# Earlier cross-attention tail and routing in the loop schedule, with the slot scatter cut into four parts

A Trainium2 kernel in raw Bass, reviewed for correctness before it was run.

## The reference

~~~python
import numpy as np
import jax
import jax.numpy as jnp
def _softmax(x, axis=-1):
    return jax.nn.softmax(x, axis=axis)
def _gelu(x):
    return jax.nn.gelu(x, approximate=True)
def _silu(x):
    return jax.nn.silu(x)
def _sigmoid(x):
    return jax.nn.sigmoid(x)
def _layernorm(x, axis=-1, eps=1e-05):
    m = jnp.mean(x, axis=axis, keepdims=True)
    v = jnp.var(x, axis=axis, keepdims=True)
    return (x - m) / jnp.sqrt(v + eps)
def _scatter_add(tgt, idx, src, axis=0):
    return tgt.at[idx].add(src)
def _segment_sum(src, seg, n):
    return jax.ops.segment_sum(src, seg, n)
kernel_name = 'mk_decoder_postln_d1_seqx_r8_ddc8bf'
def setup_inputs(seed: int=0):
    np.random.seed(seed)
    _w = jnp.asarray
    def _rec_inputs():
        import jax
        import jax.numpy as jnp
        _rk = jax.random.key(seed)
        x = -0.0002928 + 1 * jax.random.normal(jax.random.fold_in(_rk, 1), (4, 512, 128), jnp.float32)
        _lenS = 512 - jax.random.randint(jax.random.fold_in(_rk, 7), (4,), 0, max(1, 512 // 4) + 1, jnp.int32)
        _lenS2 = 77 - jax.random.randint(jax.random.fold_in(_rk, 8), (4,), 0, max(1, 77 // 4) + 1, jnp.int32)
        _ctx_1024P = jax.random.normal(jax.random.fold_in(_rk, 11), (4, 16, 128), jnp.float32)
        _ctx_1024c = jax.random.dirichlet(jax.random.fold_in(_rk, 511), 0.3 * jnp.ones((16,), jnp.float32), (4, 77))
        _ctx_1024t = jnp.einsum('bsk,bkd->bsd', _ctx_1024c, _ctx_1024P)
        _ctx_1024t = _ctx_1024t * jax.lax.rsqrt(jnp.mean(jnp.square(_ctx_1024t)) + 1e-12) * 0.953939
        ctx_1024 = -1.39393e-06 + 0.999914 * (_ctx_1024t + 0.3 * jax.random.normal(jax.random.fold_in(_rk, 611), (4, 77, 128), jnp.float32))
        return (x, ctx_1024)
    x, ctx_1024 = _rec_inputs()
    def _L0_attn_setup():
        import jax, jax.numpy as jnp
        import numpy as np
        import math
        B, S, DIM, HEADS = (2, 256, 128, 16)
        def _alibi_slopes(n_heads):
            def pow2_slopes(n):
                start = 2 ** (-2 ** (-(math.log2(n) - 3)))
                return [start * start ** i for i in range(n)]
            if math.log2(n_heads).is_integer():
                slopes = pow2_slopes(n_heads)
            else:
                closest = 2 ** math.floor(math.log2(n_heads))
                slopes = pow2_slopes(closest)
                slopes += pow2_slopes(2 * closest)[0::2][:n_heads - closest]
            return np.asarray(slopes, dtype=np.float32).reshape(n_heads, 1, 1)
        key = jax.random.key(seed)
        k1, k2, k3 = jax.random.split(key, 3)
        x = jax.random.normal(k1, (B, S, DIM), dtype=jnp.float32)
        W_qkv = jax.random.normal(k2, (3 * DIM, DIM), dtype=jnp.float32) * 0.02
        W_o = jax.random.normal(k3, (DIM, DIM), dtype=jnp.float32) * 0.02
        return {'x': x, 'W_qkv': W_qkv, 'W_o': W_o}
    _L0_attn_all = _L0_attn_setup()
    _L0_attn_in = {k: v for k, v in _L0_attn_all.items() if k in ('W_qkv', 'W_o')}
    del _L0_attn_all
    def _L0_xattn_setup():
        import jax, jax.numpy as jnp
        import numpy as np
        D_MODEL = 128
        NUM_HEADS = 16
        D_K = D_MODEL // NUM_HEADS
        def _split_heads(x, B):
            return x.reshape(B, -1, NUM_HEADS, D_K).transpose(0, 2, 1, 3)
        key = jax.random.key(seed)
        ks = jax.random.split(key, 11)
        B, S = (2, 256)
        s = 1.0 / np.sqrt(D_MODEL)
        inp = {'Q': jax.random.normal(ks[0], (B, S, D_MODEL), jnp.float32), 'K': jax.random.normal(ks[1], (B, S, D_MODEL), jnp.float32), 'V': jax.random.normal(ks[2], (B, S, D_MODEL), jnp.float32), 'Wq': jax.random.normal(ks[3], (D_MODEL, D_MODEL), jnp.float32) * s, 'bq': jnp.zeros((D_MODEL,), jnp.float32), 'Wk': jax.random.normal(ks[4], (D_MODEL, D_MODEL), jnp.float32) * s, 'bk': jnp.zeros((D_MODEL,), jnp.float32), 'Wv': jax.random.normal(ks[5], (D_MODEL, D_MODEL), jnp.float32) * s, 'bv': jnp.zeros((D_MODEL,), jnp.float32), 'Wo': jax.random.normal(ks[6], (D_MODEL, D_MODEL), jnp.float32) * s, 'bo': jnp.zeros((D_MODEL,), jnp.float32)}
        return inp
    _L0_xattn_all = _L0_xattn_setup()
    _L0_xattn_in = {k: v for k, v in _L0_xattn_all.items() if k in ('Wq', 'bq', 'Wk', 'bk', 'Wv', 'bv', 'Wo', 'bo')}
    del _L0_xattn_all
    def _L0_ffn_setup():
        import jax, jax.numpy as jnp
        import numpy as np
        E = 8
        TOP_K = 2
        B, S, D = (2, 512, 128)
        H = 512
        CAPACITY = 256
        def _moe(x, Wg, W1, b1, W2, b2):
            b, s, d = x.shape
            xf = x.reshape(b * s, d)
            logits = xf.astype(jnp.float32) @ Wg.astype(jnp.float32)
            probs = jax.nn.softmax(logits, axis=-1)
            vals, idx = jax.lax.top_k(probs, TOP_K)
            w = vals / (jnp.sum(vals, axis=-1, keepdims=True) + 1e-09)
            counts = jnp.zeros((E,), dtype=jnp.int32)
            combine = jnp.zeros((b * s, E), dtype=jnp.float32)
            for k in range(TOP_K):
                oh = jax.nn.one_hot(idx[:, k], E, dtype=jnp.int32)
                pos = jnp.cumsum(oh, axis=0) - 1 + counts[None, :]
                keep = (oh == 1) & (pos < CAPACITY)
                counts = counts + jnp.sum(keep.astype(jnp.int32), axis=0)
                combine = combine + w[:, k][:, None] * keep.astype(jnp.float32)
            out = jnp.zeros_like(xf)
            for e in range(E):
                h = jax.nn.gelu(xf @ W1[e] + b1[e])
                ye = h @ W2[e] + b2[e]
                out = out + combine[:, e][:, None].astype(xf.dtype) * ye
            return out.reshape(b, s, d)
        key = jax.random.key(seed)
        k0, k1, k2, k3 = jax.random.split(key, 4)
        return {'x': jax.random.normal(k0, (B, S, D), dtype=jnp.float32), 'Wg': jax.random.normal(k1, (D, E), dtype=jnp.float32) * 0.02, 'W1': jax.random.normal(k2, (E, D, H), dtype=jnp.float32) * 0.02, 'b1': jnp.zeros((E, H), dtype=jnp.float32), 'W2': jax.random.normal(k3, (E, H, D), dtype=jnp.float32) * 0.02, 'b2': jnp.zeros((E, D), dtype=jnp.float32)}
    _L0_ffn_all = _L0_ffn_setup()
    _L0_ffn_in = {k: v for k, v in _L0_ffn_all.items() if k in ('Wg', 'W1', 'b1', 'W2', 'b2')}
    del _L0_ffn_all
    return {'x': x, 'ctx_1024': ctx_1024, 'L0_attn_W_qkv': _L0_attn_in['W_qkv'], 'L0_attn_W_o': _L0_attn_in['W_o'], 'L0_xattn_Wq': _L0_xattn_in['Wq'], 'L0_xattn_bq': _L0_xattn_in['bq'], 'L0_xattn_Wk': _L0_xattn_in['Wk'], 'L0_xattn_bk': _L0_xattn_in['bk'], 'L0_xattn_Wv': _L0_xattn_in['Wv'], 'L0_xattn_bv': _L0_xattn_in['bv'], 'L0_xattn_Wo': _L0_xattn_in['Wo'], 'L0_xattn_bo': _L0_xattn_in['bo'], 'L0_ffn_Wg': _L0_ffn_in['Wg'], 'L0_ffn_W1': _L0_ffn_in['W1'], 'L0_ffn_b1': _L0_ffn_in['b1'], 'L0_ffn_W2': _L0_ffn_in['W2'], 'L0_ffn_b2': _L0_ffn_in['b2']}
def reference(x, ctx_1024, L0_attn_W_qkv, L0_attn_W_o, L0_xattn_Wq, L0_xattn_bq, L0_xattn_Wk, L0_xattn_bk, L0_xattn_Wv, L0_xattn_bv, L0_xattn_Wo, L0_xattn_bo, L0_ffn_Wg, L0_ffn_W1, L0_ffn_b1, L0_ffn_W2, L0_ffn_b2):
    import jax
    import jax.numpy as jnp
    def _L0_attn_ref(x, W_qkv, W_o):
        import jax, jax.numpy as jnp
        import numpy as np
        import math
        B, S, DIM, HEADS = (2, 256, 128, 16)
        def _alibi_slopes(n_heads):
            def pow2_slopes(n):
                start = 2 ** (-2 ** (-(math.log2(n) - 3)))
                return [start * start ** i for i in range(n)]
            if math.log2(n_heads).is_integer():
                slopes = pow2_slopes(n_heads)
            else:
                closest = 2 ** math.floor(math.log2(n_heads))
                slopes = pow2_slopes(closest)
                slopes += pow2_slopes(2 * closest)[0::2][:n_heads - closest]
            return np.asarray(slopes, dtype=np.float32).reshape(n_heads, 1, 1)
        b, s, d = x.shape
        h = HEADS
        hd = d // h
        scale = hd ** (-0.5)
        qkv = x @ W_qkv.T
        q, k, v = jnp.split(qkv, 3, axis=-1)
        q = q.reshape(b, s, h, hd).transpose(0, 2, 1, 3)
        k = k.reshape(b, s, h, hd).transpose(0, 2, 1, 3)
        v = v.reshape(b, s, h, hd).transpose(0, 2, 1, 3)
        scores = jnp.einsum('bhqd,bhkd->bhqk', q, k) * scale
        pos = jnp.arange(s)
        rel = (pos[None, :] - pos[:, None]).astype(scores.dtype)
        slopes = jnp.asarray(_alibi_slopes(h))
        scores = scores - slopes * rel
        causal_mask = pos[None, :] > pos[:, None]
        scores = jnp.where(causal_mask, jnp.finfo(scores.dtype).min, scores)
        weights = jax.nn.softmax(scores, axis=-1)
        out = jnp.einsum('bhqk,bhkd->bhqd', weights, v)
        out = out.transpose(0, 2, 1, 3).reshape(b, s, d)
        return out @ W_o.T
    def _L0_xattn_ref(Q, K, V, Wq, bq, Wk, bk, Wv, bv, Wo, bo):
        import jax, jax.numpy as jnp
        import numpy as np
        D_MODEL = 128
        NUM_HEADS = 16
        D_K = D_MODEL // NUM_HEADS
        def _split_heads(x, B):
            return x.reshape(B, -1, NUM_HEADS, D_K).transpose(0, 2, 1, 3)
        B, S, _ = Q.shape
        q = _split_heads(Q @ Wq.T + bq, B)
        k = _split_heads(K @ Wk.T + bk, B)
        v = _split_heads(V @ Wv.T + bv, B)
        scale = 1.0 / jnp.sqrt(jnp.asarray(D_K, q.dtype))
        scores = jnp.einsum('bhqd,bhkd->bhqk', q, k) * scale
        attn = jax.nn.softmax(scores, axis=-1)
        ctx = jnp.einsum('bhqk,bhkd->bhqd', attn, v)
        ctx = ctx.transpose(0, 2, 1, 3).reshape(B, S, D_MODEL)
        out = ctx @ Wo.T + bo
        return out
    def _L0_ffn_ref(x, Wg, W1, b1, W2, b2):
        import jax, jax.numpy as jnp
        import numpy as np
        E = 8
        TOP_K = 2
        B, S, D = (2, 512, 128)
        H = 512
        CAPACITY = 256
        def _moe(x, Wg, W1, b1, W2, b2):
            b, s, d = x.shape
            xf = x.reshape(b * s, d)
            logits = xf.astype(jnp.float32) @ Wg.astype(jnp.float32)
            probs = jax.nn.softmax(logits, axis=-1)
            vals, idx = jax.lax.top_k(probs, TOP_K)
            w = vals / (jnp.sum(vals, axis=-1, keepdims=True) + 1e-09)
            counts = jnp.zeros((E,), dtype=jnp.int32)
            combine = jnp.zeros((b * s, E), dtype=jnp.float32)
            for k in range(TOP_K):
                oh = jax.nn.one_hot(idx[:, k], E, dtype=jnp.int32)
                pos = jnp.cumsum(oh, axis=0) - 1 + counts[None, :]
                keep = (oh == 1) & (pos < CAPACITY)
                counts = counts + jnp.sum(keep.astype(jnp.int32), axis=0)
                combine = combine + w[:, k][:, None] * keep.astype(jnp.float32)
            out = jnp.zeros_like(xf)
            for e in range(E):
                h = jax.nn.gelu(xf @ W1[e] + b1[e])
                ye = h @ W2[e] + b2[e]
                out = out + combine[:, e][:, None].astype(xf.dtype) * ye
            return out.reshape(b, s, d)
        return _moe(x, Wg, W1, b1, W2, b2)
    x = _layernorm(x + _L0_attn_ref(x, L0_attn_W_qkv, L0_attn_W_o), axis=-1)
    x = _layernorm(x + _L0_xattn_ref(x, ctx_1024, ctx_1024, L0_xattn_Wq, L0_xattn_bq, L0_xattn_Wk, L0_xattn_bk, L0_xattn_Wv, L0_xattn_bv, L0_xattn_Wo, L0_xattn_bo), axis=-1)
    x = _layernorm(x + _L0_ffn_ref(x, L0_ffn_Wg, L0_ffn_W1, L0_ffn_b1, L0_ffn_W2, L0_ffn_b2), axis=-1)
    return x
_drawn_inputs = setup_inputs
def setup_inputs(seed=0):
    import zlib
    import numpy as np
    out = dict(_drawn_inputs(seed))
    spreads = {'L0_xattn_bq': (0.0, 0.301),
     'L0_xattn_bk': (0.0, 0.8),
     'L0_xattn_bv': (0.0, 0.1),
     'L0_xattn_bo': (0.0, 0.1),
     'L0_ffn_b1': (0.0, 0.64),
     'L0_ffn_b2': (0.0, 0.1)}
    factors = {'L0_attn_W_qkv': 3.269, 'L0_attn_W_o': 3.617}
    for name, (base, spread) in spreads.items():
        noise = np.random.default_rng([zlib.crc32(name.encode()), seed]).standard_normal(out[name].shape)
        drawn = base * np.exp(spread * noise) if base else spread * noise
        out[name] = jnp.asarray(drawn.astype(out[name].dtype))
    for name, factor in factors.items():
        out[name] = (out[name] * factor).astype(out[name].dtype)
    return out
~~~

## The kernel before

This version passed the check below.

Parts that the change does not touch are left out, as marked.

~~~python
from contextlib import ExitStack
import math
import numpy as np
import concourse.bass as bass
from concourse import mybir
ALU = mybir.AluOpType
ACT = mybir.ActivationFunctionType
X_AXIS = mybir.AxisListType.X
F32 = mybir.dt.float32
BF16 = mybir.dt.bfloat16
U32 = mybir.dt.uint32
P = 128
B, S, D = 4, 512, 128
H, HD = 16, 8
C = 77
NT = S // P
G = 4
NG = H // G
E, HID, CAP = 8, 512, 256
NC = HID // P
SCALE = HD ** -0.5
EPS = 1e-5
MASKED = -1e30
DROPPED = 8192.0
ROW = D + 2
Q_PARTS = (0, 0, 0, 1, 1, 2)
K_PARTS = (0, 1, 2, 0, 1, 0)
NR = HD * len(Q_PARTS)
ALIBI_ROW = NR
MAX_ROW = 96
SCORE_ROWS = 96
UNITS = {"s": 10, "x": 4}
PAIRS = {"s": 5, "x": 2}
VALUES = {"s": 4, "x": 1}
CLEARS = 6
def _s(g, b):
    return ("s", g, b)
def _x(g, b):
    return ("x", g, b)
OPENING = dict(
    exps=[None, None, _s(0, 0), _s(1, 0), _s(2, 0), _s(3, 0), _s(0, 1), _s(1, 1), _s(2, 1), _s(3, 1)],
    units={
        _s(0, 0): (0.00, 1.00),
# ... lines 44 to 49 left out
        _s(3, 1): (7.00, 8.00),
        _x(0, 0): (9.00, 9.50),
        _x(1, 0): (9.50, 10.00),
    },
    at={
# ... lines 55 to 74 left out
        ("qk_split", 1, 3): 6.99,
        ("qk_store", 3): 7.30,
        ("s_ot", 0): 7.35,
        ("s_oproj", 0): 7.55,
        ("root", "s", 0): 7.70,
        ("norm", "s", 0): 7.80,
        ("clear", 5): 7.97,
        ("s_x1t", 0): 8.10,
        ("s_xq", 0): 8.35,
        ("xq_split", 0): 8.50,
        ("xq_store", 0): 8.70,
        ("load_x", 0): 8.90,
        ("bias", 0): 9.90,
        ("max",) + _x(0, 0): 9.99,
    })
LOOP = dict(
    before=[_s(2, 1), _s(3, 1)],
    exps=[_x(0, 0), _x(1, 0), _x(2, 0), _x(3, 0), _s(0, 2), _s(1, 2), _s(2, 2), _s(3, 2)],
    units={
        _x(2, 0): (0.00, 0.50),
        _x(3, 0): (0.50, 1.00),
        _s(0, 2): (1.00, 2.00),
        _s(1, 2): (2.00, 3.00),
        _s(2, 2): (3.00, 4.00),
        _s(3, 2): (4.00, 5.00),
        _x(0, 1): (6.00, 7.00),
        _x(1, 1): (7.00, 8.00),
    },
    at={
        ("pairs",) + _x(0, 0): 0.90,
        ("load_s", 0, 2): 0.10,
        ("load_s", 1, 2): 0.10,
        ("load_s", 2, 2): 0.10,
        ("load_s", 3, 2): 0.10,
        ("load_v", 2): 0.12,
        ("max",) + _x(1, 0): 0.25,
        ("s_ot", 1): 1.50,
        ("s_oproj", 1): 2.10,
        ("root", "s", 1): 2.30,
        ("norm", "s", 1): 2.50,
        ("s_x1t", 1): 2.95,
        ("s_xq", 1): 3.30,
        ("xq_split", 1): 3.40,
        ("xq_store", 1): 3.90,
        ("load_x", 1): 5.30,
        ("x_ot", 0): 5.50,
        ("x_oproj", 0): 6.10,
        ("root", "x", 0): 6.30,
        ("norm", "x", 0): 6.45,
        ("pay", 0): 6.50,
        ("bias", 1): 6.55,
        ("x_x2t", 0): 6.80,
        ("x_logit", 0): 7.10,
        ("gate_exp", 0): 7.20,
        ("pick", 0): 7.40,
        ("x_count", 0): 7.85,
        ("send", 0): 8.10,
    })
CLOSING = dict(
    before=[_s(2, 1), _s(3, 1)],
    exps=[_x(0, 0), _x(1, 0), _x(2, 0), _x(3, 0), None, None, _x(0, 1), _x(1, 1), _x(2, 1), _x(3, 1), None, None],
    units={
        _x(2, 0): (0.00, 0.50),
        _x(3, 0): (0.50, 1.00),
        _x(0, 1): (5.00, 5.50),
        _x(1, 1): (5.50, 6.00),
        _x(2, 1): (6.00, 7.00),
        _x(3, 1): (7.00, 8.00),
    },
    at={
        ("pairs",) + _x(0, 0): 0.90,
        ("max",) + _x(1, 0): 0.25,
        ("load_expert", 0): 0.60,
        ("s_ot", 1): 1.50,
        ("load_expert", 1): 1.60,
        ("s_oproj", 1): 2.10,
        ("root", "s", 1): 2.30,
        ("norm", "s", 1): 2.50,
        ("load_expert", 2): 2.60,
        ("s_x1t", 1): 3.20,
        ("s_xq", 1): 3.30,
        ("xq_split", 1): 3.40,
        ("load_expert", 3): 3.60,
        ("xq_store", 1): 4.50,
        ("load_x", 1): 4.90,
        ("x_ot", 0): 5.20,
        ("x_oproj", 0): 5.25,
        ("root", "x", 0): 5.30,
        ("norm", "x", 0): 5.35,
        ("pay", 0): 5.40,
        ("bias", 1): 5.40,
        ("max",) + _x(0, 1): 5.97,
        ("load_expert", 4): 6.60,
        ("x_x2t", 0): 6.80,
        ("x_logit", 0): 7.40,
        ("gate_exp", 0): 7.50,
        ("load_expert", 5): 7.60,
        ("pick", 0): 7.60,
        ("x_count", 0): 8.50,
        ("load_expert", 6): 8.60,
        ("send", 0): 8.90,
        ("load_expert", 7): 9.60,
        ("x_ot", 1): 11.20,
        ("x_oproj", 1): 11.25,
        ("root", "x", 1): 11.30,
        ("norm", "x", 1): 11.35,
        ("pay", 1): 11.40,
        ("x_x2t", 1): 11.40,
        ("x_logit", 1): 11.50,
        ("gate_exp", 1): 11.60,
        ("pick", 1): 11.70,
        ("x_count", 1): 11.80,
        ("send", 1): 11.90,
    })
PHASES = (OPENING, LOOP, CLOSING)
MISC = ("out", "max", "q_proj", "k_proj", "v_proj", "s_ot", "s_oproj", "s_x1t", "s_xq",
        "x_ot", "x_oproj", "x_x2t", "x_logit", "x_count")
def _events(phase):
    at = dict(phase["at"])
    items = []
    exps = phase.get("before", [None, None]) + phase["exps"]
    for j, group in enumerate(exps, start=-2):
        if not group:
            continue
        if j >= 0:
            n = PAIRS[group[0]]
            start = at.pop(("pairs",) + group, j)
            items += [(start + (j + 1 - start) * u / n, ("pair", group, u)) for u in range(n)]
        if -1 <= j < len(phase["exps"]) - 1:
            pieces = VALUES[group[0]]
            start = at.pop(("values",) + group, j + 1 + 0.6 / pieces)
            items += [(start + p / pieces, ("values", group, p)) for p in range(pieces)]
            at.setdefault(("take",) + group, j + 2.02)
        if -2 <= j < len(phase["exps"]) - 2:
            at.setdefault(("out",) + group, j + 2.12)
    for group, (first, last) in phase["units"].items():
        n = UNITS[group[0]]
        items += [(first + (last - first) * (k + 1) / n, ("unit", group, k)) for k in range(n)]
        at.setdefault(("split",) + group, last + 0.01)
        if last + 0.25 < len(phase["exps"]):
            at.setdefault(("max",) + group, last + 0.25)
    items += [(place, what) for what, place in at.items()]
    return [what for _, what in sorted(items, key=lambda i: i[0])]
EVENTS = [_events(phase) for phase in PHASES]
class Plan:
    def __init__(self):
        self.at, self.total = [], []
        for events in EVENTS:
            at, n = {}, {"unit": 0, "pair": 0, "misc": 0, "values": 0, "turn": 0}
            for what in events:
                buffer = "misc" if what[0] in MISC else what[0]
                if buffer in n and not (buffer == "values" and what[2]):
                    at[what] = n[buffer]
                    n[buffer] += 1
                if what[0] == "out":
                    at["turn", what] = n["turn"]
                    n["turn"] += 1
            self.at.append(at)
            self.total.append(n)
    def before(self, phase, it, what, more=0):
        buffer = "misc" if what[0] in MISC else what[0]
        n = [t[buffer] for t in self.total]
        here = self.at[phase][what] + more
        return (here, it * n[1] + (n[0] + here) if phase == 1 else None, n[0] + (B - 2) * n[1] + here)[phase]
    def turn(self, phase, it, what):
        return self.before(phase, it, ("turn", what))
# ... lines 241 to 243 left out
    def batch(self, phase, it, b):
        return (b, it + b if phase == 1 else None, B - 2 + b)[phase]
def decoder(nc, a, out):
    plan = Plan()
    with ExitStack() as ctx:
        def sb(name, shape, dt=F32):
            return ctx.enter_context(nc.sbuf_tensor(name, shape, dt))
        def sem(name):
            return ctx.enter_context(nc.semaphore(name))
        def dram(name, shape, dt=F32):
            return nc.dram_tensor(name, shape, dt, kind="Internal").ap()
# ... lines 255 to 260 left out
        x2_d = dram("x2_d", (B * S, D))
        slots_d = dram("slots_d", (E * CAP, ROW))
        y_d = dram("y_d", (2 * B * S, D))
        ident = sb("ident", [P, P])
# ... lines 265 to 316 left out
        x2_t = sb("x2_t", [P, S])
        pay = sb("pay", [P, 2, NT, ROW])
        logit = sb("logit", [P, NT, E])
        prob = sb("prob", [P, NT, E])
        stat4 = sb("stat4", [P, 8, NT])
        pick = sb("pick", [P, NT, E])
        hot = sb("hot", [P, 2, NT, E])
        hotb = sb("hotb", [P, 2, NT, E], BF16)
# ... lines 325 to 327 left out
        slotf = sb("slotf", [P, 2, NT])
        slot = sb("slot", [P, 2, NT], U32)
        row_id = sb("row_id", [P, 2, NT])
        empty = sb("empty", [P, ROW])
# ... lines 332 to 340 left out
        flat = probs["s"][:].rearrange("p a b c -> p (a b c)")
        h_t = flat[:, 0:2 * NC * CAP].rearrange("p (i c s) -> p i c s", i=2, c=NC)
        xs = flat[:, 2048:2048 + E * 2 * ROW].rearrange("p (e t c) -> p e t c", e=E, t=2)
        xs_t = flat[:, 4224:4224 + E * CAP].rearrange("p (e s) -> p e s", e=E)
        yb = flat[:, 6272:6272 + 2 * 2 * D].rearrange("p (i t d) -> p i t d", i=2, t=2)
        ys = flat[:, 6784:6784 + E * 2 * D].rearrange("p (e t d) -> p e t d", e=E, t=2)
        free_x = (probs["x"][:].rearrange("p a b c -> p (a b c)"), stack_q["x"][:].bitcast(F32).rearrange("p h s -> p (h s)"))
        fin = [free_x[k // 2][:, B * S * (k % 2):B * S * (k % 2 + 1)].rearrange("p (b t d) -> p b t d", b=B, t=NT) for k in range(4)]
        p_unit = [ctx.enter_context(nc.psum_tensor(f"p_unit{i}", [P, S], F32)) for i in range(2)]
        p_pair = [ctx.enter_context(nc.psum_tensor(f"p_pair{i}", [P, 2 * S], F32)) for i in range(2)]
        p_out = ctx.enter_context(nc.psum_tensor("p_out", [P, S], F32))
        p_misc = ctx.enter_context(nc.psum_tensor("p_misc", [P, S], F32))
# ... lines 353 to 384 left out
        xq_out = sem("xq_out")
        route_step = sem("route_step")
        route_exp = sem("route_exp")
        pay_copied = sem("pay_copied")
        x2_out = sem("x2_out")
        sent = sem("sent")
        slots_in = [sem(f"slots_in{k}") for k in range(NG)]
        we_in = [sem(f"we_in{e}") for e in range(E)]
# ... lines 393 to 408 left out
        SPLITS = 4
        LN_STEPS = 3
        HOT_STEP = 16
        PICK_STEP = 19
        ROUTE_STEPS = 31
        FIN_STEPS = 4
        MASKS = PAIRS["s"]
        ALL_FILLED = 3
        CONSTS = ((wx[:], a["wx_t"]), (ctx_t[:], a["ctx_t"]), (b_col[:], a["b_col"]),
# ... lines 418 to 455 left out
        def phases(engine, body):
            body(0, None)
            with engine.Fori(0, B - 2) as i:
                body(1, i)
            body(2, None)
        @block.sync
        def _(sp):
# ... lines 463 to 488 left out
            def body(phase, it):
                at = lambda what, more=0: plan.before(phase, it, what, more)
                for what in EVENTS[phase]:
# ... lines 492 to 497 left out
                    if name == "load_s":
# ... lines 499 to 503 left out
                        elif g == 0:
                            hold(sp, pair_read, at(("pair", _x(0, 0), 0)))
                            for done in parts_out[2:]:
                                hold(sp, done, 16 * 13)
# ... lines 508 to 516 left out
                    if name == "s_oproj" and phase < 2:
                        hold(sp, misc_read, at(what, 1))
                        sp.dma_start(x_tok[:], a["x"][bass.ds((b + 1) * S, S), :].rearrange("(t p) d -> p t d", p=P)).then_inc(tok_in, 16)
                    if name == "xq_store":
                        hold(sp, xq_split, 3 * (b + 1))
                        for n in range(6):
                            sp.dma_start(xq_d[:, HD * n:HD * (n + 1), :], xq_parts[:, Q_PARTS[n], :]).then_inc(xq_out, 16)
                    if name == "load_x":
# ... lines 525 to 530 left out
                        sp.dma_start(stack_k["x"][0:NR, :, 0:C],
                                     xk_d[:, :, bass.ds(b * C, C)].rearrange("h r c -> r h c")).then_inc(xkv_in, 16)
                        sp.dma_start(v_x[0:C].rearrange("c h n -> c (h n)"), vx_d[b]).then_inc(xkv_in, 16)
                        hold(sp, xq_out, 16 * 6 * (b + 1))
# ... lines 535 to 537 left out
                    if name == "load_expert":
                        e = what[1]
                        if e == 0:
                            hold(sp, pair_read, at(("pair", _x(0, 0), 0)))
                            sp.dma_start(b1[:], a["b1"]).then_inc(we_in[0], 16)
                            sp.dma_start(b2[:], a["b2"].partition_broadcast(P)).then_inc(we_in[0], 16)
                        sp.dma_start(w1[:, e, :], a["w1"][e]).then_inc(we_in[e], 16)
                        sp.dma_start(w2[:, e, :], a["w2"][e]).then_inc(we_in[e], 16)
                    if name == "pay":
                        hold(sp, ln_done["x"], b + 1)
                        sp.dma_start(x2_d[bass.ds(b * S, S), :].rearrange("(t p) d -> p t d", p=P),
                                     pay[:, 0, :, 0:D]).then_inc(x2_out, 16)
            phases(sp, body)
            hold(sp, sent, 16 * CLEARS + 16 * 2 * NT * B)
            for k in range(NG):
                sp.dma_start(xs[:, 2 * k:2 * k + 2].rearrange("p e t c -> p (e t) c"),
                             slots_d[2 * k * CAP:2 * (k + 1) * CAP, :].rearrange("(t p) c -> p t c", p=P)).then_inc(slots_in[k], 16)
            rows = lambda t, k, b: t[(k * B + b) * S:(k * B + b + 1) * S, :].rearrange("(t p) d -> p t d", p=P)
            hold(sp, x2_out, 16 * B)
# ... lines 557 to 568 left out
        def _(pe):
# ... lines 570 to 660 left out
            def body(phase, it):
                for what in EVENTS[phase]:
# ... lines 663 to 709 left out
                    if name == "x_count":
                        pe.wait_ge(route_step, ROUTE_STEPS * b + HOT_STEP)
                        chosen = hotb[:].rearrange("p k t e -> p (k t e)")
                        mm(p_misc[:, 0:2 * NT * E], before_t[:], chosen)
# ... lines 714 to 724 left out
            def hidden(e):
# ... lines 726 to 729 left out
                for c in range(NC):
                    mm(p_pair[e % 2][:, c * CAP:(c + 1) * CAP], w1[:, e, c * P:(c + 1) * P], xs_t[:, e, :]).then_inc(h_filled, 1)
            def result(e):
                bank = (p_out, p_misc)[e % 2]
# ... lines 734 to 740 left out
                last.then_inc(y_filled, 1)
            pe.wait_ge(misc_read, plan.before(2, None, ("x_count", 1), 1))
            tokens(0)
            tokens(1)
# ... lines 745 to 752 left out
        def _(act):
# ... lines 754 to 767 left out
            act.wait_ge(bq_ready, 1)
            nc.scalar.activation(xk, p_misc[:, 0:B * C], ACT.Identity, bias=b_col[:, 1:2]).then_inc(ctx_read, 1)
            act.wait_ge(parts_out[0], 16 * 12)
            def body(phase, it):
                for what in EVENTS[phase]:
# ... lines 773 to 800 left out
                    if name == "v_proj":
                        act.wait_ge(misc_filled, plan.before(phase, it, what, 1))
                        nc.scalar.copy(v_stage[:], p_misc[:]).then_inc(misc_read, 1)
                    if name in ("s_ot", "x_ot", "s_x1t", "x_x2t"):
                        dst = {"s_ot": o_t["s"], "x_ot": o_t["x"], "s_x1t": x1_t, "x_x2t": x2_t}[name]
                        act.wait_ge(misc_filled, plan.before(phase, it, what, 1))
                        nc.scalar.copy(dst[:], p_misc[:]).then_inc(misc_read, 1)
                    if name == "s_xq":
                        act.wait_ge(misc_filled, plan.before(phase, it, what, 1))
                        if phase:
                            act.wait_ge(xq_split, 3 * b)
                            act.wait_ge(xq_out, 16 * 6 * b)
                        nc.scalar.activation(xq[:], p_misc[:], ACT.Identity, bias=bq_s[:], scale=SCALE).then_inc(xq_read, 1)
                        act.wait_ge(xq_read, b + 1)
                        nc.scalar.copy(xq_parts[:, 0], xq[:]).then_inc(misc_read, 1)
                    if name == "gate_exp":
                        act.wait_ge(misc_read, plan.before(phase, it, ("x_logit",) + what[1:], 1))
                        nc.scalar.activation(prob[:], logit[:], ACT.Exp).then_inc(route_exp, 1)
            phases(act, body)
            for e in range(E):
# ... lines 821 to 825 left out
                for c in range(NC):
                    act.wait_ge(h_filled, NC * e + 2 * (c // 2) + 2)
                    nc.scalar.activation(h_t[:, i, c, :], p_pair[i][:, c * CAP:(c + 1) * CAP], ACT.Gelu_apprx_tanh,
                                         bias=b1[:, e, c:c + 1]).then_inc(h_done, 1)
            for b in range(B):
                act.wait_ge(fin_pow, 2 * (b + 1))
                for t in range(NT):
                    last = nc.scalar.activation(fin[3][:, b, t, :], fin[0][:, b, t, :], ACT.Identity,
                                                bias=fin_shift[:, b, t:t + 1], scale=fin_rstd[:, b, t:t + 1])
                last.then_inc(fin_ready, 1)
        @block.vector
        def _(dve):
# ... lines 838 to 862 left out
            def spread(kind, b):
# ... lines 864 to 871 left out
                dve.wait_ge(step, base + 2)
                nc.vector.tensor_scalar(var_eps[kind][:], mv[kind][:, :, 1], EPS, None, ALU.add).then_inc(step, 1)
            def norm(kind, b, put):
                dve.wait_ge(ln_pow[kind], b + 1)
                for t in range(NT):
# ... lines 877 to 879 left out
            def weigh(e):
# ... lines 881 to 885 left out
                for t in range(2):
                    last = nc.vector.tensor_scalar(ys[:, e, t, :], yb[:, i, t, :], xs[:, e, t, D:D + 1], None, ALU.mult)
                last.then_inc(y_step, 1)
            def route(phase, it, rel, part):
                k = [{"x_logit": 0, "pick": 1, "x_count": PICK_STEP}[part]]
                bx = plan.batch(phase, it, rel)
                def step(ins):
                    k[0] += 1
                    ins.then_inc(route_step, 1)
                    dve.wait_ge(route_step, ROUTE_STEPS * bx + k[0])
                def per_token(t):
                    return t.unsqueeze(2).broadcast_to([P, NT, E])
                V = nc.vector
                if part == "x_logit":
                    dve.wait_ge(misc_filled, plan.before(phase, it, ("x_logit", rel), 1))
                    lg = p_misc[:, 0:NT * E].rearrange("p (t e) -> p t e", e=E)
                    step(V.tensor_reduce(stat4[:, 0, :], lg, X_AXIS, ALU.max, negate=True))
                    V.tensor_tensor(logit[:], lg, per_token(stat4[:, 0, :]), ALU.add).then_inc(misc_read, 1)
                if part == "pick":
                    dve.wait_ge(route_exp, bx + 1)
                    step(V.tensor_reduce(stat4[:, 1, :], prob[:], X_AXIS, ALU.add))
                    step(V.reciprocal(stat4[:, 2, :], stat4[:, 1, :]))
                    step(V.tensor_tensor(prob[:], prob[:], per_token(stat4[:, 2, :]), ALU.mult))
                    for c in range(2):
                        step(V.tensor_reduce(stat4[:, 3 + c, :], prob[:], X_AXIS, ALU.max))
                        step(V.tensor_tensor(pick[:], prob[:], per_token(stat4[:, 3 + c, :]), ALU.is_equal))
                        step(V.tensor_tensor(pick[:], pick[:], e_const[:, 0], ALU.mult))
                        step(V.tensor_reduce(stat4[:, 5, :], pick[:], X_AXIS, ALU.max))
                        step(V.tensor_tensor(hot[:, c], pick[:], per_token(stat4[:, 5, :]), ALU.is_equal))
                        if c == 0:
                            step(V.scalar_tensor_tensor(prob[:], hot[:, 0], -2.0, prob[:], ALU.mult, ALU.add))
                    step(V.tensor_copy(hotb[:], hot[:]))
                    assert k[0] == HOT_STEP
                    step(V.tensor_tensor(stat4[:, 6, :], stat4[:, 3, :], stat4[:, 4, :], ALU.add))
                    step(V.tensor_scalar(stat4[:, 6, :], stat4[:, 6, :], 1e-9, None, ALU.add))
                    step(V.reciprocal(stat4[:, 7, :], stat4[:, 6, :]))
                    for c in range(2):
                        V.tensor_tensor(pay[:, c, :, D], stat4[:, 3 + c, :], stat4[:, 7, :], ALU.mult)
                        V.tensor_copy(pay[:, c, :, D + 1], row_id[:, c, :])
                    assert k[0] == PICK_STEP
                if part == "x_count":
                    dve.wait_ge(misc_filled, plan.before(phase, it, ("x_count", rel), 1))
                    cum = p_misc[:, 0:2 * NT * E].rearrange("p (k t e) -> p k t e", k=2, t=NT)
                    tot = p_misc[:, 2 * NT * E:4 * NT * E].rearrange("p (k t e) -> p k t e", k=2, t=NT)
                    for t in range(NT):
                        step(V.tensor_tensor(tile_base[:, :, t + 1, :], tot[:, :, t, :], tile_base[:, :, t, :], ALU.add))
                    V.tensor_tensor(pos[:], cum, tile_base[:, :, 0:NT, :], ALU.add).then_inc(misc_read, 1)
                    step(V.tensor_scalar(first_used[:], tile_base[:, 0, NT, :], float(CAP), None, ALU.min))
                    dve.wait_ge(misc_read, plan.before(phase, it, ("x_count", rel), 1))
                    V.tensor_scalar(used[:, 0], pos[:, 0], float(CAP), DROPPED, ALU.is_ge, ALU.mult)
                    step(V.tensor_tensor(used[:, 1], pos[:, 1], first_used[:].unsqueeze(1).broadcast_to([P, NT, E]), ALU.add))
                    V.tensor_tensor(used[:, 0], used[:, 0], pos[:, 0], ALU.add)
                    step(V.tensor_scalar(used[:, 1], used[:, 1], float(CAP), DROPPED, ALU.is_ge, ALU.mult))
                    step(V.tensor_tensor(used[:, 1], used[:, 1], pos[:, 1], ALU.subtract))
                    step(V.tensor_tensor(used[:], used[:], e_const[:, 1:3], ALU.add))
                    step(V.tensor_tensor(used[:], used[:], hot[:], ALU.mult))
                    step(V.tensor_reduce(slotf[:], used[:], X_AXIS, ALU.add))
                    V.tensor_copy(tile_base[:, :, 0, :], tile_base[:, :, NT, :])
                    V.tensor_scalar(row_id[:], row_id[:], float(S), None, ALU.add)
                    step(V.tensor_copy(slot[:], slotf[:]))
                    assert k[0] == ROUTE_STEPS, k[0]
            dve.wait_ge(small_ready, 1)
            def body(phase, it):
                for what in EVENTS[phase]:
# ... lines 950 to 969 left out
                    if name == "out":
# ... lines 971 to 975 left out
                        nc.vector.tensor_tensor(o_tok[kind][:, :, G * HD * g:G * HD * (g + 1)].rearrange("p t (i d) -> p t i d", i=G),
                                                u[:, :, :, 0:HD], rsum[:, g % 2].unsqueeze(3).broadcast_to([P, NT, G, HD]),
                                                ALU.mult).then_inc(misc_read, 1)
                    if name in ("s_oproj", "x_oproj"):
                        kind = name[0]
                        dve.wait_ge(misc_filled, plan.before(phase, it, what, 1))
# ... lines 982 to 993 left out
                    if name == "xq_split":
# ... lines 995 to 1000 left out
                        nc.vector.tensor_tensor(xq_parts[:, 2], xq[:], xq_parts[:, 1], ALU.subtract).then_inc(xq_split, 1)
                    if name == "norm":
                        if what[1] == "s":
                            if phase:
                                hold(dve, bias_added, b)
                            norm("s", b, lambda t: x1[:, t, :])
                        else:
                            dve.wait_ge(sent, 16 * CLEARS + 16 * 2 * NT * b)
                            norm("x", b, lambda t: pay[:, 0, t, 0:D])
                    if name in ("x_logit", "pick", "x_count"):
                        route(phase, it, what[1], name)
            phases(dve, body)
            for e in range(E):
                dve.wait_ge(xs_filled, e + 1)
                nc.vector.tensor_copy(xs_t[:, e, :], p_unit[e % 2][:, 0:CAP]).then_inc(xs_read, 1)
                if e % 2 == 0:
                    nc.vector.tensor_copy(yrow[:, e:e + 2, :], xs[:, e:e + 2, :, D + 1])
# ... lines 1018 to 1022 left out
            for b in range(B):
# ... lines 1024 to 1033 left out
                dve.wait_ge(fin_step, FIN_STEPS * b + 3)
                nc.vector.tensor_scalar(fin_shift[:, b], fin_mv[:, b, :, 0], -1.0, None, ALU.mult)
                nc.vector.tensor_scalar(fin_rstd[:, b], fin_mv[:, b, :, 1], EPS, None, ALU.add).then_inc(fin_step, 1)
        @block.gpsimd
        def _(pool):
            g_ = nc.gpsimd
            g_.memset(stack_q["s"][:].bitcast(F32), 0.0).then_inc(filled, 1)
            g_.memset(minus_half[:], -0.5)
            g_.memset(tile_base[:], 0.0).then_inc(small_ready, 1)
            g_.memset(vx_all, 0.0).then_inc(pool_fill, 1)
            g_.memset(v_s[:], 0.0).then_inc(pool_fill, 1)
            hold(pool, pool_fill, 1)
            g_.memset(vx_all[:, :, :, HD], 1.0).then_inc(vx_ready, 1)
            hold(pool, pool_fill, 2)
            g_.memset(v_s[:, :, :, HD], 1.0)
            g_.memset(stack_q["x"][:].bitcast(F32), 0.0).then_inc(x_ready, 1)
            g_.memset(v_x[:], 0.0).then_inc(x_ready, 1)
            def body(phase, it):
                for what in EVENTS[phase]:
                    name = what[0]
                    if name == "pair" and what[1][0] == "s":
                        _, (kind, g, rel), u = what
                        b = plan.batch(phase, it, rel)
                        if u == 0:
                            if phase == 0 and rel == 0:
                                hold(pool, v_read, 1)
                            else:
                                hold(pool, vtok_in, 16 * b)
                                hold(pool, pv_done["s"], NG * (b - 1) + g + 1)
                            for t in range(NT):
                                last = g_.tensor_copy(v_s[:, t, G * g:G * g + G, 0:HD],
                                                      v_tok[:, t, G * HD * g:G * HD * (g + 1)].rearrange("p (i d) -> p i d", i=G))
                            last.then_inc(v_put, 1)
                        hold(pool, pair_read, plan.before(phase, it, what, 1))
                        pr = probs["s"][:, g % 2, u, :]
                        if u < 2:
                            view, pattern = pr.rearrange("p (i n) -> p i n", i=2)[:, :, 0:P], [[0, 2], [1, P]]
                        elif u < 4:
                            view, pattern = pr.rearrange("p (i n) -> p i n", i=2)[:, :, 0:2 * P], [[0, 2], [0, 2], [1, P]]
                        else:
                            view, pattern = pr.rearrange("p (i n) -> p i n", i=4)[:, :, 0:P], [[0, 4], [1, P]]
                        g_.affine_select(out=view, in_=view, compare_op=ALU.is_ge, fill=0.0, base=0,
                                         pattern=pattern, channel_multiplier=-1).then_inc(masked, 1)
                    if name in ("pair", "unit", "values"):
                        continue
                    b = plan.batch(phase, it, what[-1])
                    if name == "split":
                        kind, g = what[1:3]
                        hold(pool, unit_read, plan.before(phase, it, ("unit", what[1:], UNITS[kind] - 1), 1))
                        split(pool, g_, negmax[:, g].rearrange("p i t -> p (i t)"), [nm_parts[:, g, c, :] for c in range(3)],
                              nm_step[kind], SPLITS * (NG * b + g))
                    if name == "clear":
                        k = what[1]
                        if k == 0:
                            hold(pool, consts_in, 16 * len(CONSTS))
                            hold(pool, zeros_set, 1)
                        dst, src = (slots_d, empty) if k < 2 else (y_d, zeros)
                        n, part = (2, k) if k < 2 else (CLEARS - 2, k - 2)
                        dst = dst.rearrange("(n t p) c -> n p t c", n=n, p=P)[part]
                        pool.dma_start(dst, src[:].unsqueeze(1).broadcast_to(list(dst.shape))).then_inc(sent, 16)
                    if name == "root":
                        kind = what[1]
                        hold(pool, ln_step[kind], LN_STEPS * (b + 1))
                        g_.tensor_tensor(rstd[kind][:], var_eps[kind][:], minus_half[:], ALU.pow).then_inc(ln_pow[kind], 1)
                    if name == "bias":
                        if phase:
                            hold(pool, misc_read, plan.before(phase, it, ("x_oproj", what[1] - 1), 1))
                        else:
                            hold(pool, consts_in, 16 * len(CONSTS))
                        hold(pool, ln_done["s"], b + 1)
                        g_.tensor_tensor(x1_bias[:], x1[:], bo_row[:].unsqueeze(1).broadcast_to([P, NT, D]), ALU.add).then_inc(bias_added, 1)
                    if name == "pay":
                        hold(pool, ln_done["x"], b + 1)
                        g_.tensor_copy(pay[:, 1, :, 0:D], pay[:, 0, :, 0:D]).then_inc(pay_copied, 1)
                    if name == "send":
                        hold(pool, pay_copied, b + 1)
                        hold(pool, route_step, ROUTE_STEPS * (b + 1))
                        hold(pool, x2_out, 16 * (b + 1))
                        hold(pool, sent, 16 * CLEARS + 16 * 2 * NT * b)
                        for k in range(2):
                            for t in range(NT):
                                g_.indirect_dma_start(slots_d, bass.IndirectOffsetOnAxis(ap=slot[:, k, t:t + 1], axis=0),
                                                      pay[:, k, t, :], None, bounds_check=E * CAP - 1,
                                                      oob_is_err=False).then_inc(sent, 16)
            phases(pool, body)
            for e in range(E):
                hold(pool, y_step, 2 * (e + 1))
                for t in range(2):
                    g_.indirect_dma_start(y_d, bass.IndirectOffsetOnAxis(ap=yrow[:, e, t:t + 1], axis=0),
                                          ys[:, e, t, :], None, bounds_check=2 * B * S - 1,
                                          oob_is_err=False).then_inc(y_sent, 16)
            def last_root(b):
                hold(pool, fin_step, FIN_STEPS * (b + 1))
                g_.tensor_tensor(fin_rstd[:, b], fin_rstd[:, b], minus_half[:], ALU.pow).then_inc(fin_pow, 1)
                hold(pool, fin_pow, 2 * b + 1)
                g_.tensor_tensor(fin_shift[:, b], fin_shift[:, b], fin_rstd[:, b], ALU.mult).then_inc(fin_pow, 1)
            for b in range(B):
                hold(pool, fin_in[b], 32)
                g_.tensor_tensor(fin[1][:, b], fin[1][:, b], fin[2][:, b], ALU.add).then_inc(fin_added, 1)
                if b:
                    last_root(b - 1)
            last_root(B - 1)
def _constants():
    def bf16_bits(v):
        return (np.ascontiguousarray(v, np.float32).view(np.uint32) >> 16).astype(np.uint16)
    ident = np.eye(P, dtype=np.float32)
    row = np.arange(P)
    start = 2.0 ** (-2.0 ** (-(math.log2(H) - 3)))
    slopes = np.asarray([start * start ** i for i in range(H)], np.float32)
    alibi = -(slopes[:, None] * np.arange(S, dtype=np.float32)[None, :])
    parts = []
    rest = alibi
    for _ in range(3):
        parts.append(bf16_bits(rest))
        rest = rest - (parts[-1].astype(np.uint32) << 16).view(np.float32)
    expert = np.arange(E, dtype=np.float32)
    consts = np.stack([E - expert, expert * CAP, expert * CAP + CAP - 1])
    ids = (np.arange(2)[None, :, None] * B * S + np.arange(NT)[None, None, :] * P + row[:, None, None])
    empty = np.zeros((1, ROW), np.float32)
    empty[0, D + 1] = DROPPED
    return {
        "c_ident": ident, "c_identb": bf16_bits(ident),
        "c_causal": bf16_bits(np.where(row[None, :] > row[:, None], MASKED, 0.0)),
        "c_before": bf16_bits(row[:, None] < row[None, :]),
        "c_expert": np.broadcast_to(consts[None, :, None, :], (P, 3, NT, E)).astype(np.float32).copy(),
        "c_row": ids.astype(np.float32), "c_empty": empty,
        "c_alibi": np.stack(parts), "c_ones": bf16_bits(np.ones((3, H, S))),
    }
def kernel(**inputs):
# ... lines 1163 to 1166 left out
    arrays = {
        "x": tokens, "x_t": tokens.T, "ctx_t": x["ctx_1024"].reshape(B * C, D).T,
        "w_qkv_t": x["L0_attn_W_qkv"].reshape(3, D, D).transpose(2, 0, 1),
        "w_o_t": x["L0_attn_W_o"].T,
        "wx_t": np.stack([x[f"L0_xattn_W{n}"].T for n in "qkvo"], axis=1),
        "b_col": np.stack([x["L0_xattn_bq"], x["L0_xattn_bk"]], axis=1),
        "bv": x["L0_xattn_bv"].reshape(1, D), "bo": x["L0_xattn_bo"].reshape(1, D),
        "w_gate": x["L0_ffn_Wg"],
# ... lines 1175 to 1179 left out
    arrays = {k: np.ascontiguousarray(v) for k, v in arrays.items()}
    nc = _bacc.Bacc("TRN2", target_bir_lowering=False, num_devices=1)
    aps = {k: nc.dram_tensor(f"in_{k}", v.shape, mybir.dt.from_np(v.dtype), kind="ExternalInput").ap() for k, v in arrays.items()}
    aps.update({k: ap.bitcast(BF16) for k, ap in aps.items() if arrays[k].dtype == np.uint16})
    out = nc.dram_tensor("out", (B * S, D), F32, kind="ExternalOutput").ap()
    decoder(nc, aps, out)
# ... lines 1186 to 1188 left out
~~~

## The change

The change shortens the loop trip by pulling the cross-attention tail of a batch forward. The last group's output, output projection, layer norm, gating and counting now run earlier among a later batch's self-attention exponentials. The eight indirect scatters of one batch, formerly a single "send" event, become four events of two scatters each, so that the GpSimd queue can do causal masking between them. The closing phase keeps its order and only adopts the new four-part event names.

~~~diff
--- before.py
+++ after.py
@@ -116,20 +116,24 @@
         ("s_xq", 1): 3.30,
         ("xq_split", 1): 3.40,
         ("xq_store", 1): 3.90,
         ("load_x", 1): 5.30,
-        ("x_ot", 0): 5.50,
-        ("x_oproj", 0): 6.10,
-        ("root", "x", 0): 6.30,
-        ("norm", "x", 0): 6.45,
-        ("pay", 0): 6.50,
-        ("bias", 1): 6.55,
-        ("x_x2t", 0): 6.80,
-        ("x_logit", 0): 7.10,
-        ("gate_exp", 0): 7.20,
-        ("pick", 0): 7.40,
-        ("x_count", 0): 7.85,
-        ("send", 0): 8.10,
+        ("x_ot", 0): 4.90,
+        ("x_oproj", 0): 5.10,
+        ("root", "x", 0): 5.20,
+        ("norm", "x", 0): 5.35,
+        ("pay", 0): 5.40,
+        ("bias", 1): 5.50,
+        ("x_x2t", 0): 5.60,
+        ("x_logit", 0): 5.80,
+        ("gate_exp", 0): 5.90,
+        ("pick", 0): 6.00,
+        ("x_count", 0): 6.40,
+        ("send", 0, 0): 6.60,
+        ("send", 1, 0): 6.80,
+        ("send", 2, 0): 7.00,
+        ("send", 3, 0): 7.20,
+        ("out",) + _x(3, 0): 4.80,
     })
 CLOSING = dict(
     before=[_s(2, 1), _s(3, 1)],
     exps=[_x(0, 0), _x(1, 0), _x(2, 0), _x(3, 0), None, None, _x(0, 1), _x(1, 1), _x(2, 1), _x(3, 1), None, None],
@@ -171,9 +175,12 @@
         ("load_expert", 5): 7.60,
         ("pick", 0): 7.60,
         ("x_count", 0): 8.50,
         ("load_expert", 6): 8.60,
-        ("send", 0): 8.90,
+        ("send", 0, 0): 8.90,
+        ("send", 1, 0): 8.91,
+        ("send", 2, 0): 8.92,
+        ("send", 3, 0): 8.93,
         ("load_expert", 7): 9.60,
         ("x_ot", 1): 11.20,
         ("x_oproj", 1): 11.25,
         ("root", "x", 1): 11.30,
@@ -183,9 +190,12 @@
         ("x_logit", 1): 11.50,
         ("gate_exp", 1): 11.60,
         ("pick", 1): 11.70,
         ("x_count", 1): 11.80,
-        ("send", 1): 11.90,
+        ("send", 0, 1): 11.90,
+        ("send", 1, 1): 11.91,
+        ("send", 2, 1): 11.92,
+        ("send", 3, 1): 11.93,
     })
 PHASES = (OPENING, LOOP, CLOSING)
 MISC = ("out", "max", "q_proj", "k_proj", "v_proj", "s_ot", "s_oproj", "s_x1t", "s_xq",
         "x_ot", "x_oproj", "x_x2t", "x_logit", "x_count")
@@ -1105,17 +1115,18 @@
                     if name == "pay":
                         hold(pool, ln_done["x"], b + 1)
                         g_.tensor_copy(pay[:, 1, :, 0:D], pay[:, 0, :, 0:D]).then_inc(pay_copied, 1)
                     if name == "send":
-                        hold(pool, pay_copied, b + 1)
-                        hold(pool, route_step, ROUTE_STEPS * (b + 1))
-                        hold(pool, x2_out, 16 * (b + 1))
-                        hold(pool, sent, 16 * CLEARS + 16 * 2 * NT * b)
-                        for k in range(2):
-                            for t in range(NT):
-                                g_.indirect_dma_start(slots_d, bass.IndirectOffsetOnAxis(ap=slot[:, k, t:t + 1], axis=0),
-                                                      pay[:, k, t, :], None, bounds_check=E * CAP - 1,
-                                                      oob_is_err=False).then_inc(sent, 16)
+                        n = what[1]
+                        if n == 0:
+                            hold(pool, pay_copied, b + 1)
+                            hold(pool, route_step, ROUTE_STEPS * (b + 1))
+                            hold(pool, x2_out, 16 * (b + 1))
+                            hold(pool, sent, 16 * CLEARS + 16 * 2 * NT * b)
+                        for t in (n % 2 * 2, n % 2 * 2 + 1):
+                            g_.indirect_dma_start(slots_d, bass.IndirectOffsetOnAxis(ap=slot[:, n // 2, t:t + 1], axis=0),
+                                                  pay[:, n // 2, t, :], None, bounds_check=E * CAP - 1,
+                                                  oob_is_err=False).then_inc(sent, 16)
             phases(pool, body)
             for e in range(E):
                 hold(pool, y_step, 2 * (e + 1))
                 for t in range(2):
~~~

## The check

The check is the build for the chip, then a run in the instruction-level simulator with its race detector on. The run must end, and the outputs must be finite and agree with the reference within bounds. The ways it can end:

A. it passes
B. a data race: two accesses to the same memory (SBUF, PSUM or DRAM) that nothing orders, a PSUM bank conflict among them
C. a semaphore race: a wait that different increments can meet, or an increment or clear that is not ordered with a wait and can change what the wait sees
D. deadlock or hang: instructions wait on each other for ever, whether the build finds the cycle, the simulator stops, or the run times out
E. NaN or inf turns up in an output or on the way
F. wrong values: finite, but they differ from the reference by more than the check allows
G. a read of memory that was never written or still holds another tile's data, or an access out of bounds
H. the build refuses the kernel: no space, an operand or instruction that the hardware rules do not allow, or a check of the builder such as low-precision accumulation
I. the chip stops the program with an error

## The review, before the run

Every engine walks the same sorted list `EVENTS[phase]`, so the places in `at` fix each engine's program order. A moved event is safe only if its producer still comes earlier, or sits on an engine that can reach it independently.

**Attention output chain, `p_out` to `p_misc` (least trust).** In `LOOP`, `_x(3, 0)` has j = 3.
- Its single values piece stands at 3 + 1 + 0.6 = 4.60.
- Its take comes from `at.setdefault(("take",) + group, j + 2.02)`, which gives 5.02.
- Its out used to default to j + 2.12 = 5.12. The new entry `("out",) + _x(3, 0): 4.80` overrides that, and no new entry moves the take.
- The new order is values 4.60, out 4.80, x_ot 4.90, take 5.02. The old order was values, take, out, x_ot.

The bodies of take and of PE's out are not shown, but the visible code fixes their roles. Values accumulate into the one bank `p_out`. The vector engine's out reads `u[:, :, :, 0:HD]` with tokens on partitions, and "out" is listed in `MISC`, so it is a PE transpose into `p_misc`. PE needs an SBUF operand for that, so the take must be the copy out of `p_out`. The Trainium skill's PSUM page says that neither GpSimd nor DMA can reach PSUM, so the take runs on ScalarE or VectorE.

- If VectorE takes: it reaches out at 4.80 first and waits for PE's transposes. PE waits for the take, which stands later in VectorE's own stream. This is a cycle.
- If ScalarE takes: it reaches x_ot at 4.90 first, at `act.wait_ge(misc_filled, plan.before(phase, it, what, 1))`. That count needs PE past out, and PE is waiting for the take at 5.02. This is a cycle too.

An earlier take should not release PE. Takes and outs follow the same group order, so the take counted for this turn is this group's own. The stall would come on the first loop trip. `CLOSING` keeps 5.02, 5.12, 5.20 for batch 0 and 11.02, 11.12, 11.20 for batch 1.

**Scatter split.** n = 0..3 gives (k, t) = (0; 0,1), (0; 2,3), (1; 0,1), (1; 2,3). These are the same eight DMAs, each adding 16, so `16 * 2 * NT` per batch still holds. The holds at n = 0 precede the rest on the same queue. `what[-1]` is still the batch in `("send", n, b)`. Safe.

**`pay` and `slot` reuse.** The next batch's norm waits with `dve.wait_ge(sent, 16 * CLEARS + 16 * 2 * NT * b)` before VectorE rewrites `pay`, and later `slot`. Ending the sends at 7.20 changes nothing there. Safe.

**`x1_bias`.** "bias" 1 at 5.50 waits for `misc_read` of `("x_oproj", what[1] - 1)`, now at 5.10. Safe.

**Layer norm.** x_oproj 5.10, root 5.20, norm 5.35, pay 5.40. `ln_step`, `ln_pow` and `ln_done` keep their direction. Safe.

**Routing.** x_x2t 5.60, x_logit 5.80, gate_exp 5.90, pick 6.00, x_count 6.40, first send 6.60. The chain is in order, and the `ROUTE_STEPS` arithmetic is untouched. Safe.

**GpSimd waiting at send 6.60.** PE's x_count at 6.40 follows no values later than those of `_s(1, 2)`, whose masks precede 6.60 on GpSimd. No cycle there.

**`misc` counts.** `Plan` recounts from the new order, and the number of misc events per trip is unchanged. The tie at 4.80 with pair u = 4 of `_s(0, 2)` falls pair first, because the sort is stable.

**Numerics, shapes, memory.** No operand, dtype or size changes. If the waits were somehow met by an older take, the result would be a race or wrong values, which is much less likely.

A 0.06, B 0.03, C 0.01, D 0.87, E 0.005, F 0.015, G 0.005, H 0.005, I 0.00

Forecast: D

## The result

The version deadlocked.

~~~text
DeadlockException: Deadlock detected!
simulate(): machine quiescent with 15 timeline(s) still parked — deadlock:
  core 0 I-1883: parked on DeviceAcquire { device: Engine { engine: PE, component: WAIT_STAGE }, role: OTHER, parts: DeviceParts { mask: 65535, mode: 0 } }
  core 0 I-1883: parked on SemWait { wait: SyncWait { sync_type: semaphore, id: 141, ant_name: Some("out_read"), wait_mode: sem_ge_reg, wait_value: None, wait_reg: Some("PE_tmp_1880") }, receive_overhead_ns: 29 }
  core 0 I-1884: parked on DeviceAcquire { device: Engine { engine: PE, component: WAIT_STAGE }, role: OTHER, parts: DeviceParts { mask: 65535, mode: 0 } }
  core 0 I-1885: parked on DeviceAcquire { device: Engine { engine: PE, component: WAIT_STAGE }, role: OTHER, parts: DeviceParts { mask: 65535, mode: 0 } }
  core 0 I-1886: parked on DeviceAcquire { device: Engine { engine: PE, component: WAIT_STAGE }, role: OTHER, parts: DeviceParts { mask: 65535, mode: 0 } }
  core 0 I-1888: parked on DeviceAcquire { device: Engine { engine: PE, component: WAIT_STAGE }, role: OTHER, parts: DeviceParts { mask: 65535, mode: 0 } }
  core 0 I-3098: parked on SemWait { wait: SyncWait { sync_type: semaphore, id: 142, ant_name: Some("misc_filled"), wait_mode: sem_ge_reg, wait_value: None, wait_reg: Some("Activation_tmp_3095") }, receive_overhead_ns: 8 }
  core 0 I-309: parked on SemWait { wait: SyncWait { sync_type: semaphore, id: 143, ant_name: Some("misc_read"), wait_mode: sem_ge_reg, wait_value: None, wait_reg: Some("SP_tmp_306") }, receive_overhead_ns: 0 }
  core 0 I-3100: parked on DeviceAcquire { device: Engine { engine: Activation, component: WAIT_STAGE }, role: OTHER, parts: DeviceParts { mask: 65535, mode: 0 } }
  core 0 I-4004: parked on SemWait { wait: SyncWait { sync_type: semaphore, id: 142, ant_name: Some("misc_filled"), wait_mode: sem_ge_reg, wait_value: None, wait_reg: Some("DVE_tmp_4001") }, receive_overhead_ns: 7 }
  core 0 I-4006: parked on DeviceAcquire { device: Engine { engine: DVE, component: WAIT_STAGE }, role: OTHER, parts: DeviceParts { mask: 65535, mode: 0 } }
  core 0 I-5099: parked on SemWait { wait: SyncWait { sync_type: semaphore, id: 137, ant_name: Some("pair_read"), wait_mode: sem_ge_reg, wait_value: None, wait_reg: Some("Pool_tmp_5096") }, receive_overhead_ns: 8 }
  Core 0: PE waits for ACT, ACT waits for PE.
  The program has branches, so an instruction said to be still to come may never run.
[cut]
~~~

## The repair

A later version passed the same check. Against the failing version:

~~~diff
--- before.py
+++ after.py
@@ -126,19 +126,21 @@
         ("x_x2t", 0): 5.60,
         ("x_logit", 0): 5.80,
         ("gate_exp", 0): 5.90,
         ("pick", 0): 6.00,
         ("x_count", 0): 6.40,
         ("send", 0, 0): 6.60,
         ("send", 1, 0): 6.80,
         ("send", 2, 0): 7.00,
         ("send", 3, 0): 7.20,
-        ("out",) + _x(3, 0): 4.80,
+        ("values",) + _x(3, 0): 4.30,
+        ("take",) + _x(3, 0): 4.45,
+        ("out",) + _x(3, 0): 4.70,
     })
 CLOSING = dict(
     before=[_s(2, 1), _s(3, 1)],
     exps=[_x(0, 0), _x(1, 0), _x(2, 0), _x(3, 0), None, None, _x(0, 1), _x(1, 1), _x(2, 1), _x(3, 1), None, None],
     units={
         _x(2, 0): (0.00, 0.50),
         _x(3, 0): (0.50, 1.00),
         _x(0, 1): (5.00, 5.50),
         _x(1, 1): (5.50, 6.00),
~~~

## Why

**The fault.** The line `("out",) + _x(3, 0): 4.80,` in `LOOP` moves one step of a three-step handoff and leaves the middle step behind. `_events` places the steps of a group by its position `j`, and in `LOOP` `_x(3, 0)` has j = 3:

- values: `j + 1 + 0.6 / pieces` with `VALUES["x"]` = 1 gives 4.60;
- take: `at.setdefault(("take",) + group, j + 2.02)` gives 5.02;
- out: the default `j + 2.12` would give 5.12, but `setdefault` finds the key already set and keeps 4.80.

The change also sets `("x_ot", 0): 4.90`. Every engine walks the same sorted list, so the order is values 4.60, out 4.80, x_ot 4.90, pair 5.00, take 5.02. Before the change it was values, take, out, x_ot.

**The cycle, in code order.**

- PE reaches out at 4.80. It must have the take's copy of `p_out`, so it waits on `out_read`. The report parks PE's I-1883 on that semaphore.
- ScalarE's x_ot at 4.90 stands before its take at 5.02. At x_ot, `act.wait_ge(misc_filled, plan.before(phase, it, what, 1))` asks for a `p_misc` fill that PE issues after out. The report parks Activation on `misc_filled`.

PE waits at 4.80 for ScalarE's 5.02, and ScalarE waits at 4.90 for a PE instruction later than 4.80. The tool states it as `PE waits for ACT, ACT waits for PE.`

**The other engines follow.** VectorE is parked on `misc_filled`, which fits its side of out at 4.80. Pool is parked on `pair_read`, which fits the pair `_s(1, 2)` u = 0 at 5.00: ScalarE never gets that far. SP is parked on `misc_read`, which also cannot advance.

**The repair.** It places values at 4.30, take at 4.45 and out at 4.70, all ahead of x_ot at 4.90. The line that breaks the cycle is `("take",) + _x(3, 0): 4.45,`: ScalarE now reaches its take before it blocks on `misc_filled`, so PE gets its increment.

Values moves with it, so that the take at 4.45 still follows the values whose result it copies. Whether take alone at 4.45 would have failed is not settled. Moving out from 4.80 to 4.70 looks like pacing, since 4.80 already lies after 4.45. This is a cure: it restores the order in which data passes from PE to ScalarE to PE, and silences no check. A take between 4.60 and 4.80, with the other two left alone, should also break this cycle (not run).

**What has nothing to do with it.** The split of "send" into four events, the renamed sends in `CLOSING`, and the earlier root, norm, pay, bias, gating and counting all stay in the version that passes.

**Not settled.** The bodies of take and of PE's out are left out. That the take runs on ScalarE is read from the tool's line and the name `out_read`. The report does not name the event behind each instruction or the loop trip. By the code the order is the same on every trip, so the first should stop. Which event SP stands in cannot be told.

## On a chip

It would hang on a chip as well. The Trainium skill's architecture overview gives each engine its own instruction stream, synchronised only by semaphores, and its hang-debugging page names an unsatisfiable set of semaphore waits as a cause of hangs; the order of the waits comes from the code and the tool's report. No chip run is shown.

## The review in hindsight

The review was right, in both the letter and the place. The deciding step was to compute the take's default place, "which gives 5.02", and to set it beside the new places: "values 4.60, out 4.80, x_ot 4.90, take 5.02". It noticed that the override moved out but "no new entry moves the take".

The body of the take was not visible, so it used the rule that only ScalarE and VectorE could be reading `p_out`, and found a cycle in each case. The report confirms the ScalarE case: PE on `out_read`, Activation on `misc_filled`. VectorE's park on `misc_filled` also fits what it says of out.

Its other clearances hold up as well. The scatter split, the `pay` and `slot` reuse, `x1_bias`, the routing order and the send at 6.60 are unchanged in the version that passes. Its remark that the stall comes on the first loop trip follows from the code, but the report does not state it.

## What to carry to other kernels

When one step of a producer, copy, consumer chain is moved by hand in a shared schedule, recompute the places of the steps that still take defaults, and list the whole chain in sorted order. Then read each engine's own order: if an engine meets a wait on a later result before it performs the copy that this result needs, the waits form a cycle. An override that silently wins over a `setdefault` is a good place to start, because its neighbours do not move with it.
